# A change to a kernel

A Trainium2 kernel in raw Bass. Each change is traced through the code before it is run; then its result is given, and at the end why.

## The inputs

From the reference program:

~~~python
kernel_name = 'mk_conv_seq_d1_conv_nchw1024_r2_447b41'
_drawn_inputs = setup_inputs
def setup_inputs(seed: int=0):
    np.random.seed(seed)
    _w = jnp.asarray
    def _rec_inputs():
        import jax
        import jax.numpy as jnp
        _gk = jax.random.key(seed)
        x = -4.65e-05 + 0.9999 * jax.random.normal(jax.random.fold_in(_gk, 1), (8, 512, 32, 48), jnp.float32)
        return x
    x = _rec_inputs()
    def _L0_conv_setup():
        import jax, jax.numpy as jnp
        import numpy as np
        EPS = 1e-12
        key = jax.random.key(seed)
        k1, k2, k3, k4 = jax.random.split(key, 4)
        B, C, H, W_sp = (8, 512, 32, 48)
        N = 40
        x = jax.random.normal(k1, (B, C, H, W_sp), dtype=jnp.float32)
        centroids = jax.random.normal(k2, (N, C), dtype=jnp.float32)
        W = jax.random.normal(k3, (C, C), dtype=jnp.float32) * 0.02
        b = jax.random.normal(k4, (C,), dtype=jnp.float32) * 0.02
        return {'x': x, 'centroids': centroids, 'W': W, 'b': b}
    _L0_conv_all = _L0_conv_setup()
    _L0_conv_in = {k: v for k, v in _L0_conv_all.items() if k in ('centroids', 'W', 'b')}
    del _L0_conv_all
    return {'x': x, 'L0_conv_centroids': _L0_conv_in['centroids'], 'L0_conv_W': _L0_conv_in['W'], 'L0_conv_b': _L0_conv_in['b']}
def setup_inputs(seed=0):
    import zlib
    import numpy as np
    out = dict(_drawn_inputs(seed))
    spreads = {}
    factors = {}
    for name, (base, spread) in spreads.items():
        noise = np.random.default_rng([zlib.crc32(name.encode()), seed]).standard_normal(out[name].shape)
        drawn = base * np.exp(spread * noise) if base else spread * noise
        out[name] = jnp.asarray(drawn.astype(out[name].dtype))
    for name, factor in factors.items():
        out[name] = (out[name] * factor).astype(out[name].dtype)
    return out
~~~

## The kernel

This version passes the check below. Parts that the changes do not touch are left out, as marked.

~~~python
from contextlib import ExitStack
import numpy as np
import concourse.bass as bass
from concourse import mybir
F32 = mybir.dt.float32
F32R = mybir.dt.float32r
BF16 = mybir.dt.bfloat16
ALU = mybir.AluOpType
ACT = mybir.ActivationFunctionType
AXIS_X = mybir.AxisListType.X
P = 128
BATCH, C, HW, N = 8, 512, 32 * 48, 40
KC = C // P
UNIT = 512
PARTS = HW // UNIT
UNITS = BATCH * PARTS
TILES = UNIT // P
Q = 4
QT = UNIT // Q
BLK = 32
NPAD = 64
HALF = TILES // 2
COPIES = 3
USED = COPIES * N
NK = P
LAG = 2
LOW = P // 2
EPS = 1e-12
TAIL = UNITS - 1 - PARTS
SPLIT = 2
DIRECT = 3
TURNED = (PARTS + 1, PARTS + 2)
TURNS = ((PARTS + 1, (0,)), (PARTS + 1, (1,)), (PARTS + 1, (2, 3)), (PARTS + 2, (0, 1)), (PARTS + 2, (2, 3)))
KEPT = 5
def wait(eng, sem, value):
    if value > 0:
        eng.wait_ge(sem, value)
def y_on_vector(g, h):
    return g == 0 or (g == 1 or g >= TAIL) and h == 1
def low_on_vector(g, h):
    return (g == 1 or g >= TAIL) and h == 1
def made(on_vector, g, h):
    by_vector = sum(on_vector(*divmod(i, 2)) for i in range(2 * g + h + 1))
    return by_vector, 2 * g + h + 1 - by_vector
def split(g):
    return g > 2 * PARTS and g % PARTS < SPLIT
def splits(g):
    return sum(split(i) for i in range(g + 1))
def sum_order(b):
    return (0, 1, 2) if b == 0 else (1, 2, 0) if b == 1 else (2, 0, 1)
def by_vector(g):
    return sum(i not in TURNED for i in range(PARTS, g + 1))
def blocks_loaded(g):
    return sum(i not in TURNED and (g - i) % 2 == 0 for i in range(PARTS, g + 1))
def folded(g):
    return max(0, g + 1 - DIRECT)
def build(nc, x, cent, w, bias, out):
    ctx = ExitStack()
    with ctx:
        def sb(name, shape, dt):
            return ctx.enter_context(nc.sbuf_tensor(name, shape, dt))
        def ps(name, shape):
            return ctx.enter_context(nc.psum_tensor(name, shape, F32))
        def sem(name):
            return ctx.enter_context(nc.semaphore(name))
        X = [sb(f"x{j}", [P, KC, HW], F32) for j in range(2)]
        XS = [sb(f"xs{j}", [P, C // BLK, QT], F32) for j in range(2)]
        XT = sb("xt", [P, PARTS, TILES, C], F32)
        XR = sb("xr", [P, SPLIT, TILES, C], F32)
        Z = [sb(f"z{j}", [P, KC, UNIT], F32) for j in range(2)]
        SQ = sb("sq", [P, 2, UNIT], F32)
        upper_sum = sb("upper_sum", [LOW, UNIT], F32)
        SHL = sb("shl", [P, UNIT], F32R)
        YH = [sb(f"yh{j}", [P, KC, UNIT], F32R) for j in range(2)]
        YL = [sb(f"yl{j}", [P, KC, UNIT], F32R) for j in range(2)]
        WH = sb("wh", [P, KC, C], F32R)
        WL = sb("wl", [P, KC, C], F32R)
        OUT = [sb(f"o{j}", [P, KC, UNIT], F32) for j in range(2)]
# ... lines 79 to 84 left out
        part = sb("part", [NK, C], BF16)
        G = sb("g", [NK, C], BF16)
        cols = sb("cols", [P, 6], F32)
# ... lines 88 to 93 left out
        bcol = sb("bcol", [P, KC], F32)
# ... lines 95 to 99 left out
        cstat = sb("cstat", [P, 7], F32)
        Wraw = OUT[0]
        select0 = OUT[1][:, 0, 0:NK]
        select_rows = select0[:, 0:USED].rearrange("p (r n) -> p r n", r=COPIES)
        craw, csq = SQ[:, 0, :], SQ[:, 1, :]
        column_tiles = (slice(0, N), slice(NPAD, NPAD + N))
        main, gat, fa = ps("main", [P, 2, UNIT]), ps("gat", [P, 2, UNIT]), ps("fa", [P, 2, UNIT])
        al, sumP = ps("al", [P, UNIT]), ps("sump", [P, UNIT])
        simP = [fa[:, 0, 0:256], fa[:, 1, 0:256], fa[:, 0, 256:512]]
        simT = fa[:, :, :].rearrange("p a (s h n) -> p (a s h) n", h=2, n=NPAD)[:, 0:PARTS * TILES, 0:N]
        first = fa[:, 1, 384:384 + PARTS * TILES]
        ohP = fa[:, :, :].rearrange("p a n -> p (a n)").bitcast(BF16)
        def mean(b):
            return al[0:NK, :] if b == 0 else fa[0:NK, 0, :]
        first_in = [[sem(f"first_in{u}_{k}") for k in range(KC)] for u in range(PARTS)]
        x_in = [[sem(f"x_in{j}_{u}") for u in range(PARTS)] for j in range(2)]
        xs_in = [sem(f"xs_in{j}") for j in range(2)]
        w_in, b_in = sem("w_in"), sem("b_in")
        c_in = [sem(f"c_in{j}") for j in range(2)]
        out_done = [sem(f"out_done{j}") for j in range(2)]
        warm_done = sem("warm_done")
        ones_done, const_done, ident_done = sem("ones_done"), sem("const_done"), sem("ident_done")
        cT_ps, cT_done, norm_step = sem("ct_ps"), sem("ct_done"), sem("norm_step")
        wT_ps, wh_done, wl_done = sem("wt_ps"), sem("wh_done"), sem("wl_done")
        xp_done, xe_dve, xe_act = sem("xp_done"), sem("xe_dve"), sem("xe_act")
        sims_done, simS_done, simT_done = sem("sims_done"), sem("sims_kept"), sem("simt_done")
        arg_step, oh_done, oh3_done = sem("arg_step"), sem("oh_done"), sem("oh3_done")
        ohP_done, ohT_in, ohT_done = sem("ohp_done"), sem("oht_in"), sem("oht_done")
        tr_done, c_done, cop_done = sem("tr_done"), sem("c_done"), sem("cop_done")
        sumsH_done, sumsL_done = sem("sumsh_done"), sem("sumsl_done")
        rc_step, mean_step, rest_step, g_ready = sem("rc_step"), sem("mean_step"), sem("rest_step"), sem("g_ready")
        gat_done, z_done, sq_done = sem("gat_done"), sem("z_done"), sem("sq_done")
        pair_done, s_done, sh_done, sl_done = sem("pair_done"), sem("s_done"), sem("sh_done"), sem("sl_done")
        rest1_done, rest2_done = sem("rest1_done"), sem("rest2_done")
        upper_done, fold_done = sem("upper_done"), sem("fold_done")
        two_done, four_done = sem("two_done"), sem("four_done")
        one_done, exp_done, za_done = sem("one_done"), sem("exp_done"), sem("za_done")
        y_pool, y_dve, hi_done = sem("y_pool"), sem("y_dve"), sem("hi_done")
        lo_pool, lo_dve = sem("lo_pool"), sem("lo_dve")
        main_done, relu_done = sem("main_done"), sem("relu_done")
        x_rows = x.rearrange("b (k p) s -> b p k s", p=P)
        x_blocks = x.rearrange("b (m j) s -> b j m s", j=BLK)
        out_rows = out.rearrange("b (k p) s -> b p k s", p=P)
        block = ctx.enter_context(nc.Block())
        def wT(k):
            return (gat[:, 0, :], gat[:, 1, :], main[:, 0, :], main[:, 1, :])[k]
        def span(g):
            return slice(g % PARTS * UNIT, (g % PARTS + 1) * UNIT)
        def pair(h):
            return slice(2 * h, 2 * h + 2)
        def banks(g, h):
            return main if g < LAG and h == 1 else gat
        def squares(g, h):
            if g < DIRECT:
                return (OUT[0][:, :, :], OUT[1][:, :, :], XR[:, 0, :, :])[g][:, pair(h), :]
            return SQ[:, :, :] if h == 0 else gat[:, :, :]
        def turn_bank(tiles):
            first_tile = tiles[0] % HALF
            return (gat, main)[tiles[0] // HALF][:, first_tile:first_tile + len(tiles), :]
        def halfword(words, which):
            return words.rearrange("p t c -> p (t c)").bitcast(BF16).rearrange("p (c w) -> p c w", w=2)[:, :, which]
        def plain(g):
            return g < PARTS or g in TURNED
        def wait_onehot(eng, b):
            if b == 0:
                eng.wait_ge(ohT_done, 1)
            else:
                eng.wait_ge(ohT_in, 16 * b)
        def wait_y(eng, g, h):
            by_vector, by_pool = made(y_on_vector, g, h)
            if y_on_vector(g, h):
                eng.wait_ge(y_dve, by_vector)
            else:
                eng.wait_ge(y_pool, by_pool)
        def wait_low(eng, g, h):
            by_vector, by_pool = made(low_on_vector, g, h)
            if low_on_vector(g, h):
                eng.wait_ge(lo_dve, by_vector)
            else:
                eng.wait_ge(lo_pool, by_pool)
        @block.sync
        def _(sp):
            def load_x(g):
                b, u = divmod(g, PARTS)
                if b >= 2:
                    for h in range(2):
                        wait_y(sp, g - 2 * PARTS, h)
                sp.dma_start(X[b % 2][:, :, span(g)], x_rows[b, :, :, span(g)]).then_inc(x_in[b % 2][u], 16)
            def load_xs(g):
                if blocks_loaded(g) > 1:
                    wait(sp, tr_done, by_vector(g - 2))
                for q in range(Q):
                    at = g % PARTS * UNIT + q * QT
                    sp.dma_start(XS[g % 2][q * BLK:(q + 1) * BLK, :, :], x_blocks[g // PARTS, :, :, at:at + QT]
                                 ).then_inc(xs_in[g % 2], 16)
            def transpose_onehot(b):
                sp.wait_ge(oh3_done, b + 1)
                wait(sp, gat_done, 2 * PARTS * (b - 1))
                sp.dma_start_transpose(ohT[b % 2][:, :].rearrange("n (s i) -> n s i", i=P),
                                       oh3[:, :, :].rearrange("p s n -> p (s n)")).then_inc(ohT_in, 16)
            def store(g):
                sp.wait_ge(relu_done, KC * (g + 1))
                sp.dma_start(out_rows[g // PARTS, :, :, span(g)], OUT[g % 2][:, :, :]).then_inc(out_done[g % 2], 16)
            sp.dma_start(craw[column_tiles[0], :], cent).then_inc(c_in[0], 16)
            for u in range(PARTS):
                for k in range(KC):
                    sp.dma_start(X[0][:, k, span(u)], x_rows[0, :, k, span(u)]).then_inc(first_in[u][k], 16)
                    if (u, k) == (0, 1):
                        sp.dma_start(craw[column_tiles[1], :], cent).then_inc(c_in[1], 16)
            sp.dma_start(Wraw[:, :, :], w.rearrange("(k p) c -> p k c", p=P)).then_inc(w_in, 16)
            with nc.allow_non_contiguous_dma(reason="512 bias values, once"):
                sp.dma_start(bcol[:, :], bias.rearrange("(k p) -> p k", p=P)).then_inc(b_in, 16)
            load_x(3)
            load_x(4)
            load_x(5)
            load_xs(3)
            load_xs(6)
            transpose_onehot(1)
            load_xs(7)
            load_x(6)
            load_x(7)
            load_xs(8)
            for g in range(PARTS, UNITS):
                store(g - 3)
                if g + 5 < UNITS:
                    load_x(g + 5)
                if g % PARTS == 1 and g // PARTS + 1 < BATCH:
                    transpose_onehot(g // PARTS + 1)
                if g + 6 < UNITS:
                    load_xs(g + 6)
            store(UNITS - 3)
            store(UNITS - 2)
            g = UNITS - 1
            for o in range(KC):
                sp.wait_ge(relu_done, KC * g + o + 1)
                sp.dma_start(out[BATCH - 1, o * P:(o + 1) * P, span(g)], OUT[g % 2][:, o, :]
                             ).then_inc(out_done[g % 2], 16)
            sp.wait_ge(out_done[1 - g % 2], 16 * (UNITS // 2))
            sp.wait_ge(out_done[g % 2], 16 * (UNITS // 2 - 1 + KC))
        @block.gpsimd
        def _(pool):
            pool.memset(ones[:, :].bitcast(F32), 1.0).then_inc(ones_done, 1)
            pool.memset(ident[:, :], 0.0).then_inc(ident_done, 1)
            pool.memset(select0, 0.0).then_inc(ident_done, 1)
            pool.memset(below2[:, :], 0.0).then_inc(ident_done, 1)
            pool.memset(below3[:, :], 0.0).then_inc(ident_done, 1)
            pool.wait_ge(ident_done, 4)
            pool.affine_select(out=ident[:, :], in_=ident[:, :], compare_op=ALU.not_equal, fill=1.0,
                               base=0, pattern=[[-1, P]], channel_multiplier=1).then_inc(ident_done, 1)
            pool.affine_select(out=select_rows, in_=select_rows, compare_op=ALU.not_equal, fill=1.0,
                               base=0, pattern=[[0, COPIES], [-1, N]], channel_multiplier=1).then_inc(ident_done, 1)
            for m, rows in ((below2, N), (below3, 2 * N)):
                pool.affine_select(out=m[:, :], in_=m[:, :], compare_op=ALU.is_gt, fill=-1.0,
                                   base=rows, pattern=[[0, 1]], channel_multiplier=-1).then_inc(const_done, 1)
            pool.wait_ge(ident_done, 6)
            pool.affine_select(out=select_rows, in_=select_rows, compare_op=ALU.not_equal, fill=1.0,
                               base=-NPAD, pattern=[[0, COPIES], [-1, N]], channel_multiplier=1
                               ).then_inc(ident_done, 1)
            pool.tensor_copy(identb[:, :], ident[:, :]).then_inc(const_done, 1)
            pool.wait_ge(ident_done, 7)
            pool.tensor_copy(select[:, :], select0).then_inc(const_done, 1)
            def y_half(g, h):
                if y_on_vector(g, h):
                    return
                pool.wait_ge(za_done, 2 * g + h + 1)
                z = Z[g % 2][:, pair(h), :]
                pool.tensor_tensor(z, z, X[g // PARTS % 2][:, pair(h), span(g)], ALU.add).then_inc(y_pool, 1)
            def low_half(g, h):
                if low_on_vector(g, h):
                    return
                pool.wait_ge(hi_done, 2 * g + h + 1)
                wait(pool, main_done, KC * (g - 1))
                pool.tensor_tensor(YL[g % 2][:, pair(h), :], Z[g % 2][:, pair(h), :],
                                   YH[g % 2][:, pair(h), :].bitcast(F32), ALU.subtract).then_inc(lo_pool, 1)
            def first_rest(g):
                pool.wait_ge(tr_done, by_vector(g))
                xt = XT[:, g % PARTS, :, :]
                pool.tensor_tensor(XR[:, g % PARTS, :, :].rearrange("p t c -> p (t c)"),
                                   xt.rearrange("p t c -> p (t c)"), halfword(xt, 1), ALU.subtract
                                   ).then_inc(rest1_done, 1)
            def add_chunks(g):
                for h in range(2):
                    sq = squares(g, h)
                    pool.wait_ge(sq_done, 2 * g + h + 1)
                    pool.tensor_tensor(sq[:, 0, :], sq[:, 0, :], sq[:, 1, :], ALU.add).then_inc(two_done, 1)
                pool.wait_ge(two_done, 2 * g + 2)
                first_two, last_two = squares(g, 0)[:, 0, :], squares(g, 1)[:, 0, :]
                pool.tensor_tensor(first_two, first_two, last_two, ALU.add).then_inc(four_done, 1)
            add_chunks(0)
            add_chunks(1)
            for g in range(UNITS):
                y_half(g, 0)
                y_half(g, 1)
                low_half(g, 0)
                low_half(g, 1)
                if g + 5 < UNITS and split(g + 5):
                    first_rest(g + 5)
        @block.vector
        def _(dve):
            v_ = nc.vector
            def keep_transposed():
                dve.wait_ge(xp_done, 1)
                v_.tensor_copy(XT[:, 0, 0:HALF, :], gat[:, :, :]).then_inc(xe_dve, 1)
            def transpose_half(g, h):
                M = C // BLK
                blocks = slice(h * M // 2, (h + 1) * M // 2)
                if h == 0:
                    dve.wait_ge(xs_in[g % 2], 16 * Q * blocks_loaded(g))
                    dve.wait_ge(c_done, g // PARTS * PARTS)
                last = v_.transpose(XT[:, g % PARTS, :, :].rearrange("p t (m j) -> p m t j", j=BLK)[:, blocks, :, :],
                                    XS[g % 2][:, blocks, :])
                if h == 1:
                    last.then_inc(tr_done, 1)
            def second_rest(g):
                dve.wait_ge(rest1_done, splits(g))
                xr = XR[:, g % PARTS, :, :]
                v_.tensor_tensor(halfword(xr, 0), xr.rearrange("p t c -> p (t c)"), halfword(xr, 1), ALU.subtract
                                 ).then_inc(rest2_done, 1)
            def best_sims(b):
                dve.wait_ge(simT_done, b + 1)
                wait(dve, oh_done, b)
                v_.tensor_reduce(best[:, :], simT, AXIS_X, ALU.max).then_inc(arg_step, 1)
            def first_best(b):
                shape = [P, PARTS * TILES, N]
# ... lines 324 to 329 left out
                dve.wait_ge(arg_step, 4 * b + 3)
                v_.tensor_reduce(first, rank[:, :, :], AXIS_X, ALU.max).then_inc(arg_step, 1)
                dve.wait_ge(arg_step, 4 * b + 4)
                wait(dve, c_done, PARTS * b)
                wait(dve, oh3_done, b)
                v_.tensor_tensor(oh[:, :, 0:N], rank[:, :, :], first.unsqueeze(2).to_broadcast(shape), ALU.is_equal
                                 ).then_inc(oh_done, 1)
            def counts(b):
                dve.wait_ge(ohT_done, b + 1)
                wait(dve, g_ready, b)
                v_.tensor_scalar(count1[:, :], count[:, :], 1.0, None, ALU.max).then_inc(rc_step, 1)
                dve.wait_ge(rc_step, 2 * b + 1)
                v_.reciprocal(rcount[:, :], count1[:, :]).then_inc(rc_step, 1)
            def low_clusters(b):
                dve.wait_ge(sumsH_done, b + 1)
                wait(dve, cop_done, b)
                v_.tensor_tensor(sumsL[:, :], sumP[:, :], sumsH[:, :].bitcast(F32), ALU.subtract
                                 ).then_inc(sumsL_done, 1)
            def rest_of_mean(b):
                dve.wait_ge(mean_step, 2 * b + 2)
                v_.scalar_tensor_tensor(out=mean(b), in0=part[:, :], scalar=below2[:, :], in1=mean(b),
                                        op0=ALU.mult, op1=ALU.add).then_inc(rest_step, 1)
                dve.wait_ge(rest_step, 2 * b + 1)
                v_.tensor_copy(part[:, :], mean(b)).then_inc(rest_step, 1)
            def parts_of_mean(b):
                dve.wait_ge(rest_step, 2 * b + 2)
                wait(dve, gat_done, 2 * PARTS * b)
                v_.scalar_tensor_tensor(out=G[:, :], in0=part[:, :], scalar=below3[:, :], in1=mean(b),
                                        op0=ALU.mult, op1=ALU.add).then_inc(g_ready, 1)
            def delta(g, h):
                dve.wait_ge(gat_done, 2 * g + h + 1)
                if g >= 2:
                    wait_low(dve, g - 2, h)
                v_.tensor_tensor(Z[g % 2][:, pair(h), :], banks(g, h)[:, :, :],
                                 X[g // PARTS % 2][:, pair(h), span(g)], ALU.subtract).then_inc(z_done, 1)
            def add_chunks(g, h):
                sq = squares(g, h)
                dve.wait_ge(sq_done, 2 * g + h + 1)
                v_.tensor_tensor(sq[:, 0, :], sq[:, 0, :], sq[:, 1, :], ALU.add).then_inc(two_done, 1)
                if h == 1:
                    dve.wait_ge(two_done, 2 * g + 2)
                    first_two = squares(g, 0)[:, 0, :]
                    v_.tensor_tensor(first_two, first_two, sq[:, 0, :], ALU.add).then_inc(four_done, 1)
            def add_squares(g):
                upper = squares(g, 1)
                dve.wait_ge(sq_done, 2 * g + 2)
                v_.tensor_tensor(SQ[:, 0, :], SQ[:, 0, :], upper[:, 0, :], ALU.add).then_inc(pair_done, 1)
                v_.tensor_tensor(upper[:, 1, :], SQ[:, 1, :], upper[:, 1, :], ALU.add).then_inc(pair_done, 1)
                dve.wait_ge(pair_done, 2 * folded(g))
                wait(dve, za_done, 2 * g)
                v_.tensor_tensor(al[:, :], SQ[:, 0, :], upper[:, 1, :], ALU.add).then_inc(s_done, 1)
            def fold(g):
                dve.wait_ge(upper_done, folded(g))
                v_.tensor_tensor(al[0:LOW, :], upper_sum[:, :], al[0:LOW, :], ALU.add).then_inc(fold_done, 1)
            def low_sum(g):
                dve.wait_ge(sh_done, folded(g))
                v_.tensor_tensor(SHL[LOW:P, :], al[0:LOW, :], SHL[0:LOW, :].bitcast(F32), ALU.subtract
                                 ).then_inc(sl_done, 1)
            def scale(g, h):
                dve.wait_ge(exp_done, g + 1)
                z = Z[g % 2][:, pair(h), :]
                v_.tensor_tensor(z, z, al[:, :].unsqueeze(1).to_broadcast([P, 2, UNIT]), ALU.mult
                                 ).then_inc(za_done, 1)
            def y_half(g, h):
                if not y_on_vector(g, h):
                    return
                dve.wait_ge(za_done, 2 * g + h + 1)
                z = Z[g % 2][:, pair(h), :]
                v_.tensor_tensor(z, z, X[g // PARTS % 2][:, pair(h), span(g)], ALU.add).then_inc(y_dve, 1)
            def low_half(g, h):
                if not low_on_vector(g, h):
                    return
                dve.wait_ge(hi_done, 2 * g + h + 1)
                wait(dve, main_done, KC * (g - 1))
                v_.tensor_tensor(YL[g % 2][:, pair(h), :], Z[g % 2][:, pair(h), :],
                                 YH[g % 2][:, pair(h), :].bitcast(F32), ALU.subtract).then_inc(lo_dve, 1)
            def low_weights(k):
                dve.wait_ge(wh_done, k + 1)
                v_.tensor_tensor(WL[:, k, :], wT(k), WH[:, k, :].bitcast(F32), ALU.subtract).then_inc(wl_done, 1)
            v_.memset(cT[:, :, N:NPAD], 0.0).then_inc(cT_done, 1)
            v_.memset(cstat[:, 0:1], 1.0).then_inc(norm_step, 1)
            v_.memset(oh[:, :, :], 0.0).then_inc(const_done, 1)
            v_.memset(oh3[:, :, USED:NK], 0.0).then_inc(const_done, 1)
            for n in range(N):
                last = v_.memset(weight[:, n:n + 1], float(NPAD - n))
            last.then_inc(const_done, 1)
            dve.wait_ge(norm_step, 4)
            s = lambda c: cstat[:, c:c + 1]
            v_.tensor_scalar(s(2), s(1), EPS, None, ALU.max).then_inc(norm_step, 1)
            dve.wait_ge(norm_step, 5)
            v_.reciprocal(s(3), s(2)).then_inc(norm_step, 1)
            dve.wait_ge(norm_step, 6)
            v_.scalar_tensor_tensor(out=s(4), in0=s(0), scalar=s(3), in1=s(2),
                                    op0=ALU.mult, op1=ALU.add).then_inc(norm_step, 1)
            dve.wait_ge(norm_step, 7)
            v_.tensor_scalar(s(5), s(4), 0.5, EPS, ALU.mult, ALU.max).then_inc(norm_step, 1)
            dve.wait_ge(norm_step, 8)
            v_.reciprocal(s(6), s(5)).then_inc(norm_step, 1)
# ... lines 428 to 454 left out
            counts(1)
            delta(2, 0)
            y_half(1, 1)
            delta(2, 1)
            rest_of_mean(1)
            parts_of_mean(1)
            add_chunks(2, 0)
            low_half(1, 1)
            add_chunks(2, 1)
            transpose_half(6, 0)
            for g in range(PARTS, UNITS):
                b, p = divmod(g, PARTS)
                beside = b + 1 < BATCH
                delta(g, 0)
                if g == PARTS:
                    transpose_half(g + 3, 1)
                scale(g - 1, 0)
                scale(g - 1, 1)
                delta(g, 1)
                y_half(g - 1, 1)
                if beside and p < 2:
                    transpose_half(g + 4, 0)
                if beside and p == 2:
                    low_clusters(b + 1)
                    counts(b + 1)
# ... lines 480 to 492 left out
                if beside and p == 2:
                    parts_of_mean(b + 1)
                    if g + 4 < UNITS:
                        transpose_half(g + 4, 0)
                        transpose_half(g + 4, 1)
                if g + 3 < UNITS and split(g + 3):
                    second_rest(g + 3)
            g = UNITS - 1
            scale(g, 0)
            scale(g, 1)
            y_half(g, 1)
            low_half(g, 1)
        @block.scalar
        def _(act):
            a_ = nc.scalar
            def keep_transposed(u, half):
                act.wait_ge(xp_done, 2 * u + half + 1)
                a_.activation(XT[:, u, HALF * half:HALF * (half + 1), :], (gat, main)[half][:, :, :],
                              ACT.Copy).then_inc(xe_act, 1)
            def keep_turned(step):
                g, tiles = TURNS[step]
                act.wait_ge(xp_done, PARTS * 2 + step + 1)
                a_.activation(XT[:, g % PARTS, tiles[0]:tiles[-1] + 1, :], turn_bank(tiles), ACT.Copy
                              ).then_inc(xe_act, 1)
            def square(g, h):
                act.wait_ge(z_done, 2 * g + h + 1)
                if g < LAG:
                    act.wait_ge(wT_ps, KC)
                    act.wait_ge(const_done, 7)
                elif h == 0:
                    wait(act, s_done, folded(g - 1))
                a_.activation(squares(g, h), Z[g % 2][:, pair(h), :], ACT.Square).then_inc(sq_done, 1)
            def move_upper(g):
                act.wait_ge(s_done, folded(g))
                a_.activation(upper_sum[:, :], al[LOW:P, :], ACT.Copy).then_inc(upper_done, 1)
            def high_sum(g):
                act.wait_ge(fold_done, folded(g))
                wait(act, one_done, g)
                a_.activation(SHL[0:LOW, :], al[0:LOW, :], ACT.Copy).then_inc(sh_done, 1)
            def exp(g):
                act.wait_ge(one_done, g + 1)
                a_.activation(al[:, :], al[:, :], ACT.Exp, scale=-1.0 / C).then_inc(exp_done, 1)
            def high_half(g, h):
                wait_y(act, g, h)
                wait(act, main_done, KC * (g - 1))
                a_.activation(YH[g % 2][:, pair(h), :], Z[g % 2][:, pair(h), :], ACT.Copy).then_inc(hi_done, 1)
            def relu(g, o):
                if g < 0:
                    return
                act.wait_ge(main_done, KC * g + o + 1)
                if o == 0:
                    wait(act, out_done[g % 2], 16 * (g // 2))
                a_.activation(OUT[g % 2][:, o, :], main[:, o % 2, :], ACT.Relu, bias=bcol[:, o:o + 1]
                              ).then_inc(relu_done, 1)
            def copy_sims(g):
                b, u = divmod(g, PARTS)
                act.wait_ge(sims_done, g + 1)
                wait(act, simT_done, b)
                dst, src = simS[:, u, :, :].rearrange("p t s -> p (t s)"), simP[u]
                if not plain(g):
                    dst = simS[:, u, :, :].rearrange("p t (q i) -> p q t i", q=Q)
                    src = simP[u].rearrange("p (q t i) -> p q t i", q=Q, t=HALF)
                a_.activation(dst, src, ACT.Copy, scale=cstat[:, 6:7]).then_inc(simS_done, 1)
            def copy_onehot(b):
                act.wait_ge(oh_done, b + 1)
                if b > 0:
                    if b == 1:
                        act.wait_ge(ohP_done, 1)
                    else:
                        act.wait_ge(ohT_in, 16 * (b - 1))
                a_.activation(oh3[:, :, 0:USED].rearrange("p s (r n) -> p s r n", r=COPIES), oh[:, :, 0:N].unsqueeze(2).to_broadcast(
                    [P, PARTS * TILES, COPIES, N]), ACT.Copy).then_inc(oh3_done, 1)
            def evacuate_onehot():
                act.wait_ge(ohP_done, 1)
                a_.activation(ohT[0][:, :], ohP[0:NK, 0:HW], ACT.Copy, accum_out=count[:, :]
                              ).then_inc(ohT_done, 1)
            def count_onehot(b):
                wait_onehot(act, b)
                act.wait_ge(simT_done, b + 1)
                wait(act, g_ready, b)
                a_.activation(simS[:, :, :, :].rearrange("p u t s -> p (u t s)").bitcast(BF16)[0:NK, 0:HW],
                              ohT[b % 2][:, :], ACT.Copy, accum_out=count[:, :]).then_inc(ohT_done, 1)
            def copy_sums(b):
                act.wait_ge(c_done, PARTS * (b + 1))
                wait(act, cop_done, b)
                a_.activation(sumsH[:, :], sumP[:, :], ACT.Copy).then_inc(sumsH_done, 1)
            def scale_means(b):
                act.wait_ge(rc_step, 2 * b + 2)
                act.wait_ge(cop_done, b + 1)
                a_.activation(mean(b), mean(b), ACT.Copy, scale=rcount[:, :]).then_inc(mean_step, 1)
            def high_means(b):
                act.wait_ge(mean_step, 2 * b + 1)
                wait(act, g_ready, b)
                a_.activation(part[:, :], mean(b), ACT.Copy).then_inc(mean_step, 1)
            act.wait_ge(cT_done, 1)
            a_.activation(warm[:, :], cT[:, 0, N:N + 1], ACT.Exp).then_inc(warm_done, 1)
            act.wait_ge(norm_step, 1)
            act.wait_ge(cT_ps, 1)
            a_.activation(cT[:, :, 0:N], sumP[:, 0:KC * N].rearrange("p (k n) -> p k n", k=KC),
                          ACT.Copy).then_inc(cT_done, 1)
            for rows, loaded in zip(column_tiles, c_in):
                act.wait_ge(loaded, 16)
                a_.activation(csq[rows, :], craw[rows, :], ACT.Square, accum_out=cstat[rows, 0:1]
                              ).then_inc(norm_step, 1)
            act.wait_ge(norm_step, 3)
            a_.activation(cstat[:, 1:2], cstat[:, 0:1], ACT.Sqrt).then_inc(norm_step, 1)
            act.wait_ge(norm_step, 9)
            act.wait_ge(warm_done, 1)
            a_.activation(warm[:, :], cstat[:, 6:7], ACT.Exp).then_inc(warm_done, 1)
            def high_weights(k):
                act.wait_ge(wT_ps, k + 1)
                a_.activation(WH[:, k, :], wT(k), ACT.Copy).then_inc(wh_done, 1)
            copy_sims(0)
            copy_sims(1)
# ... lines 607 to 651 left out
            for g in range(PARTS, UNITS):
# ... lines 653 to 695 left out
                if beside and p == 1:
                    copy_onehot(b + 1)
            g = UNITS - 1
            relu(g - 2, 3)
            exp(g)
            relu(g - 1, 0)
            high_half(g, 0)
            relu(g - 1, 1)
            high_half(g, 1)
            relu(g - 1, 2)
            relu(g - 1, 3)
            for o in range(KC):
                relu(g, o)
        @block.tensor
        def _(pe):
            t_ = nc.tensor
            def similarities(g):
                b, u = divmod(g, PARTS)
                if b > 0:
                    pe.wait_ge(x_in[b % 2][u], 16 * ((b + 1) // 2))
                if b == 1:
                    pe.wait_ge(ohT_done, 1)
                wait(pe, g_ready, b if b > 1 else 0)
                if u == 2:
                    pe.wait_ge(simS_done, PARTS * b + 1)
                rows = X[b % 2]
                for k in range(KC):
                    if b == 0:
                        pe.wait_ge(first_in[u][k], 16)
                    for h in range(2):
# ... lines 726 to 730 left out
                        last = t_.matmul(simP[u][NPAD * h:NPAD * (h + 1), :], cT[:, k, :], toks,
                                         start=(k == 0), stop=(k == KC - 1))
                last.then_inc(sims_done, 1)
            def transpose_sims(b):
                pe.wait_ge(simS_done, PARTS * (b + 1))
                for u in range(PARTS):
                    for t in range(HALF):
                        s = u * HALF + t
                        last = t_.transpose(fa[:, s // 4, (s % 4) * P:(s % 4 + 1) * P], simS[:, u, t, :], ident[:, :])
                last.then_inc(simT_done, 1)
            def slot(u, t):
                return u * TILES + t
            def transpose_onehot():
                pe.wait_ge(oh3_done, 1)
                for s in range(PARTS * TILES):
                    last = t_.transpose(ohP[0:NK, s * P:(s + 1) * P], oh3[:, s, :], identb[:, :])
                last.then_inc(ohP_done, 1)
            def sum_clusters(b, u):
                opens, closes = u == sum_order(b)[0], u == sum_order(b)[-1]
                if opens:
                    pe.wait_ge(oh_done, b + 1)
                    wait(pe, sumsL_done, b)
                if PARTS * b + u in TURNED:
                    pe.wait_ge(xe_act, KEPT + 3 + 2 * TURNED.index(PARTS * b + u))
# ... lines 755 to 765 left out
                for t in range(HALF):
                    for i, x_part in enumerate(x_parts):
                        for h in range(2):
                            tile = HALF * h + t
                            last = t_.matmul(sumP[NPAD * h:NPAD * (h + 1), :], onehot[:, slot(u, tile), :],
                                             x_part[:, tile * C:(tile + 1) * C],
                                             start=(opens and t == 0 and i == 0),
                                             stop=(closes and t == HALF - 1 and i == len(x_parts) - 1))
                last.then_inc(c_done, 1)
            def add_halves(b):
                pe.wait_ge(sumsH_done, b + 1)
                pe.wait_ge(sumsL_done, b + 1)
                rows = select[:, :]
                t_.matmul(mean(b), rows, sumsH[:, :], start=True, stop=False)
                t_.matmul(mean(b), rows, sumsL[:, :], start=False, stop=True).then_inc(cop_done, 1)
            def gather(g, h):
                b = g // PARTS
# ... lines 783 to 801 left out
                for j in range(2):
                    k = 2 * h + j
                    last = t_.matmul(banks(g, h)[:, j, :], G[:, k * P:(k + 1) * P], toks, start=True, stop=True)
                last.then_inc(gat_done, 1)
            def sum_squares(g):
                pe.wait_ge(sh_done, folded(g))
                pe.wait_ge(sl_done, folded(g))
                t_.matmul(al[:, :], ones[:, :], SHL[:, :], start=True, stop=True).then_inc(one_done, 1)
            def sum_squares_direct(g):
                pe.wait_ge(four_done, g + 1)
                wait(pe, za_done, 2 * g)
                t_.matmul(al[:, :], ones[:, :].bitcast(F32), squares(g, 0)[:, 0, :], start=True, stop=True
                          ).then_inc(one_done, 1)
            def convolve(g, o, ks=range(KC)):
                if ks[0] == 0:
                    wait(pe, relu_done, KC * g + o - 1)
                rows = slice(o * P, (o + 1) * P)
                for k in ks:
                    if o == 0 and k % 2 == 0:
                        pe.wait_ge(hi_done, 2 * g + k // 2 + 1)
                        wait_low(pe, g, k // 2)
                    t_.matmul(main[:, o % 2, :], WH[:, k, rows], YH[g % 2][:, k, :], start=(k == 0), stop=False)
                    t_.matmul(main[:, o % 2, :], WH[:, k, rows], YL[g % 2][:, k, :], start=False, stop=False)
                    last = t_.matmul(main[:, o % 2, :], WL[:, k, rows], YH[g % 2][:, k, :], start=False,
                                     stop=(k == KC - 1))
                if ks[-1] == KC - 1:
                    last.then_inc(main_done, 1)
            def transpose_x(u, half):
                if (u, half) == (1, 0):
                    pe.wait_ge(xe_dve, 1)
                elif u > 0:
                    pe.wait_ge(xe_act, 2 * (u - 1) + half)
                for t in range(HALF):
                    at = u * UNIT + (HALF * half + t) * P
                    for k in range(KC):
                        last = t_.transpose((gat, main)[half][:, t, k * P:(k + 1) * P], X[0][:, k, at:at + P],
                                            ident[:, :])
                last.then_inc(xp_done, 1)
            def turn(step):
                g, tiles = TURNS[step]
# ... lines 842 to 847 left out
                for i, t in enumerate(tiles):
                    at = g % PARTS * UNIT + t * P
                    for k in range(KC):
                        last = t_.transpose(turn_bank(tiles)[:, i, k * P:(k + 1) * P], X[1][:, k, at:at + P],
                                            ident[:, :])
                last.then_inc(xp_done, 1)
            def keep_busy(times):
                for _ in range(times):
                    t_.matmul(al[:, 0:P], ones[:, :].bitcast(F32), ones[:, :].bitcast(F32), start=True, stop=True)
            pe.wait_ge(ones_done, 1)
            keep_busy(5)
            pe.wait_ge(ident_done, 5)
            pe.wait_ge(c_in[0], 16)
            for k in range(KC):
                last = t_.transpose(sumP[:, k * N:(k + 1) * N], craw[0:N, k * P:(k + 1) * P], ident[0:N, 0:N])
            last.then_inc(cT_ps, 1)
            keep_busy(2)
            pe.wait_ge(cT_done, 2)
            def transpose_weights(k):
                pe.wait_ge(w_in, 16)
                pe.wait_ge(xe_act, 4 if k < 2 else 5)
                for o in range(KC):
                    last = t_.transpose(wT(k)[:, o * P:(o + 1) * P], Wraw[:, o, k * P:(k + 1) * P], ident[:, :])
                last.then_inc(wT_ps, 1)
            def high_passes(ks):
                for o in range(2):
                    for k in ks:
                        for weights in (WH, WL):
                            t_.matmul(main[:, o, :], weights[:, k, o * P:(o + 1) * P], YH[0][:, k, :],
                                      start=(k == 0 and weights is WH), stop=False)
# ... lines 878 to 923 left out
            for h in range(2):
                wait_low(pe, 0, h)
                for o in range(2):
# ... lines 927 to 929 left out
                    if h == 1:
                        last.then_inc(main_done, 1)
            gather(2, 1)
            convolve(0, 2)
            convolve(0, 3)
            for g in range(PARTS, UNITS):
# ... lines 936 to 944 left out
                else:
# ... lines 946 to 951 left out
                        similarities(3 * b + 4)
                    if beside and p == 1:
                        similarities(3 * b + 5)
                convolve(g - LAG, 1)
                if beside and p == 1:
                    transpose_sims(b + 1)
                convolve(g - LAG, 2)
                convolve(g - LAG, 3)
                sum_squares(g)
            for g in range(UNITS - LAG, UNITS):
                for o in range(KC):
                    convolve(g, o)
def kernel(x, L0_conv_centroids, L0_conv_W, L0_conv_b):
    import concourse.bacc as bacc
    from concourse.bass_utils import run_bass_kernel_spmd
    nc = bacc.Bacc("TRN2", target_bir_lowering=False, num_devices=1, dynamic_dma_scratch_size=2048)
    x = np.asarray(x)
    shape = x.shape
    arrays = {
        "x": np.ascontiguousarray(x).reshape(BATCH, C, HW),
        "centroids": np.ascontiguousarray(L0_conv_centroids),
        "w": np.ascontiguousarray(L0_conv_W),
        "bias": np.ascontiguousarray(L0_conv_b),
    }
    args = [nc.dram_tensor(n, a.shape, F32, kind="ExternalInput").ap() for n, a in arrays.items()]
    out = nc.dram_tensor("out", (BATCH, C, HW), F32, kind="ExternalOutput").ap()
    build(nc, *args, out)
    got = run_bass_kernel_spmd(nc, [arrays], core_ids=[0])
    return got.results[0]["out"].reshape(shape)
~~~

## The check

Each version is built for the chip and then run in the instruction-level simulator with its race detector on. The run must end, and the outputs must be finite and agree with the reference within bounds. A version can fail by a data race, a semaphore race, a deadlock, NaN or inf, wrong values, a read of memory that it has not written, or a refusal by the build. The simulator fills memory that was never written with NaN and refuses most reads of bytes that still belong to an earlier tile.

## Change 1, to the kernel above

~~~diff
--- before.py
+++ after.py
@@ -109,13 +109,14 @@
         simT = fa[:, :, :].rearrange("p a (s h n) -> p (a s h) n", h=2, n=NPAD)[:, 0:PARTS * TILES, 0:N]
         first = fa[:, 1, 384:384 + PARTS * TILES]
         ohP = fa[:, :, :].rearrange("p a n -> p (a n)").bitcast(BF16)
+        second_half = gat[:, 0, 0:UNIT // 2]
         def mean(b):
             return al[0:NK, :] if b == 0 else fa[0:NK, 0, :]
         first_in = [[sem(f"first_in{u}_{k}") for k in range(KC)] for u in range(PARTS)]
         x_in = [[sem(f"x_in{j}_{u}") for u in range(PARTS)] for j in range(2)]
         xs_in = [sem(f"xs_in{j}") for j in range(2)]
         w_in, b_in = sem("w_in"), sem("b_in")
-        c_in = [sem(f"c_in{j}") for j in range(2)]
+        c_in = sem("c_in")
         out_done = [sem(f"out_done{j}") for j in range(2)]
         warm_done = sem("warm_done")
         ones_done, const_done, ident_done = sem("ones_done"), sem("const_done"), sem("ident_done")
@@ -136,7 +137,7 @@
         one_done, exp_done, za_done = sem("one_done"), sem("exp_done"), sem("za_done")
         y_pool, y_dve, hi_done = sem("y_pool"), sem("y_dve"), sem("hi_done")
         lo_pool, lo_dve = sem("lo_pool"), sem("lo_dve")
-        main_done, relu_done = sem("main_done"), sem("relu_done")
+        main_done, relu_done, last_done = sem("main_done"), sem("relu_done"), sem("last_done")
         x_rows = x.rearrange("b (k p) s -> b p k s", p=P)
         x_blocks = x.rearrange("b (m j) s -> b j m s", j=BLK)
         out_rows = out.rearrange("b (k p) s -> b p k s", p=P)
@@ -200,12 +201,10 @@
             def store(g):
                 sp.wait_ge(relu_done, KC * (g + 1))
                 sp.dma_start(out_rows[g // PARTS, :, :, span(g)], OUT[g % 2][:, :, :]).then_inc(out_done[g % 2], 16)
-            sp.dma_start(craw[column_tiles[0], :], cent).then_inc(c_in[0], 16)
+            sp.dma_start(craw[0:N, :], cent).then_inc(c_in, 16)
             for u in range(PARTS):
                 for k in range(KC):
                     sp.dma_start(X[0][:, k, span(u)], x_rows[0, :, k, span(u)]).then_inc(first_in[u][k], 16)
-                    if (u, k) == (0, 1):
-                        sp.dma_start(craw[column_tiles[1], :], cent).then_inc(c_in[1], 16)
             sp.dma_start(Wraw[:, :, :], w.rearrange("(k p) c -> p k c", p=P)).then_inc(w_in, 16)
             with nc.allow_non_contiguous_dma(reason="512 bias values, once"):
                 sp.dma_start(bcol[:, :], bias.rearrange("(k p) -> p k", p=P)).then_inc(b_in, 16)
@@ -230,12 +229,19 @@
             store(UNITS - 3)
             store(UNITS - 2)
             g = UNITS - 1
-            for o in range(KC):
+            for o in range(KC - 1):
                 sp.wait_ge(relu_done, KC * g + o + 1)
                 sp.dma_start(out[BATCH - 1, o * P:(o + 1) * P, span(g)], OUT[g % 2][:, o, :]
                              ).then_inc(out_done[g % 2], 16)
+            at, rows = span(g).start, slice((KC - 1) * P, C)
+            sp.wait_ge(relu_done, KC * UNITS)
+            sp.dma_start(out[BATCH - 1, rows, at:at + UNIT // 2], OUT[g % 2][:, KC - 1, 0:UNIT // 2]
+                         ).then_inc(out_done[g % 2], 16)
+            sp.wait_ge(last_done, 1)
+            sp.dma_start(out[BATCH - 1, rows, at + UNIT // 2:at + UNIT], OUT[g % 2][:, KC - 1, UNIT // 2:UNIT]
+                         ).then_inc(out_done[g % 2], 16)
             sp.wait_ge(out_done[1 - g % 2], 16 * (UNITS // 2))
-            sp.wait_ge(out_done[g % 2], 16 * (UNITS // 2 - 1 + KC))
+            sp.wait_ge(out_done[g % 2], 16 * (UNITS // 2 + KC))
         @block.gpsimd
         def _(pool):
             pool.memset(ones[:, :].bitcast(F32), 1.0).then_inc(ones_done, 1)
@@ -461,12 +467,12 @@
             add_chunks(2, 0)
             low_half(1, 1)
             add_chunks(2, 1)
-            transpose_half(6, 0)
             for g in range(PARTS, UNITS):
                 b, p = divmod(g, PARTS)
                 beside = b + 1 < BATCH
                 delta(g, 0)
                 if g == PARTS:
+                    transpose_half(g + 3, 0)
                     transpose_half(g + 3, 1)
                 scale(g - 1, 0)
                 scale(g - 1, 1)
@@ -502,6 +508,9 @@
             scale(g, 1)
             y_half(g, 1)
             low_half(g, 1)
+            dve.wait_ge(main_done, KC * UNITS + 1)
+            v_.tensor_scalar(OUT[g % 2][:, KC - 1, UNIT // 2:UNIT], second_half, bcol[:, KC - 1:KC], 0.0, ALU.add,
+                             ALU.max).then_inc(last_done, 1)
         @block.scalar
         def _(act):
             a_ = nc.scalar
@@ -536,13 +545,13 @@
                 wait_y(act, g, h)
                 wait(act, main_done, KC * (g - 1))
                 a_.activation(YH[g % 2][:, pair(h), :], Z[g % 2][:, pair(h), :], ACT.Copy).then_inc(hi_done, 1)
-            def relu(g, o):
+            def relu(g, o, cols=slice(0, UNIT)):
                 if g < 0:
                     return
                 act.wait_ge(main_done, KC * g + o + 1)
                 if o == 0:
                     wait(act, out_done[g % 2], 16 * (g // 2))
-                a_.activation(OUT[g % 2][:, o, :], main[:, o % 2, :], ACT.Relu, bias=bcol[:, o:o + 1]
+                a_.activation(OUT[g % 2][:, o, cols], main[:, o % 2, cols], ACT.Relu, bias=bcol[:, o:o + 1]
                               ).then_inc(relu_done, 1)
             def copy_sims(g):
                 b, u = divmod(g, PARTS)
@@ -590,9 +599,9 @@
             act.wait_ge(cT_ps, 1)
             a_.activation(cT[:, :, 0:N], sumP[:, 0:KC * N].rearrange("p (k n) -> p k n", k=KC),
                           ACT.Copy).then_inc(cT_done, 1)
-            for rows, loaded in zip(column_tiles, c_in):
-                act.wait_ge(loaded, 16)
-                a_.activation(csq[rows, :], craw[rows, :], ACT.Square, accum_out=cstat[rows, 0:1]
+            act.wait_ge(c_in, 16)
+            for rows in column_tiles:
+                a_.activation(csq[rows, :], craw[0:N, :], ACT.Square, accum_out=cstat[rows, 0:1]
                               ).then_inc(norm_step, 1)
             act.wait_ge(norm_step, 3)
             a_.activation(cstat[:, 1:2], cstat[:, 0:1], ACT.Sqrt).then_inc(norm_step, 1)
@@ -704,8 +713,9 @@
             high_half(g, 1)
             relu(g - 1, 2)
             relu(g - 1, 3)
-            for o in range(KC):
+            for o in range(KC - 1):
                 relu(g, o)
+            relu(g, KC - 1, slice(0, UNIT // 2))
         @block.tensor
         def _(pe):
             t_ = nc.tensor
@@ -812,20 +822,18 @@
                 wait(pe, za_done, 2 * g)
                 t_.matmul(al[:, :], ones[:, :].bitcast(F32), squares(g, 0)[:, 0, :], start=True, stop=True
                           ).then_inc(one_done, 1)
-            def convolve(g, o, ks=range(KC)):
-                if ks[0] == 0:
-                    wait(pe, relu_done, KC * g + o - 1)
+            def convolve(g, o, cols=slice(0, UNIT)):
+                wait(pe, relu_done, KC * g + o - 1)
                 rows = slice(o * P, (o + 1) * P)
-                for k in ks:
+                tile = main[:, o % 2, cols] if cols.start == 0 else second_half
+                for k in range(KC):
                     if o == 0 and k % 2 == 0:
                         pe.wait_ge(hi_done, 2 * g + k // 2 + 1)
                         wait_low(pe, g, k // 2)
-                    t_.matmul(main[:, o % 2, :], WH[:, k, rows], YH[g % 2][:, k, :], start=(k == 0), stop=False)
-                    t_.matmul(main[:, o % 2, :], WH[:, k, rows], YL[g % 2][:, k, :], start=False, stop=False)
-                    last = t_.matmul(main[:, o % 2, :], WL[:, k, rows], YH[g % 2][:, k, :], start=False,
-                                     stop=(k == KC - 1))
-                if ks[-1] == KC - 1:
-                    last.then_inc(main_done, 1)
+                    t_.matmul(tile, WH[:, k, rows], YH[g % 2][:, k, cols], start=(k == 0), stop=False)
+                    t_.matmul(tile, WH[:, k, rows], YL[g % 2][:, k, cols], start=False, stop=False)
+                    last = t_.matmul(tile, WL[:, k, rows], YH[g % 2][:, k, cols], start=False, stop=(k == KC - 1))
+                last.then_inc(main_done, 1)
             def transpose_x(u, half):
                 if (u, half) == (1, 0):
                     pe.wait_ge(xe_dve, 1)
@@ -857,11 +865,11 @@
             pe.wait_ge(ones_done, 1)
             keep_busy(5)
             pe.wait_ge(ident_done, 5)
-            pe.wait_ge(c_in[0], 16)
+            pe.wait_ge(c_in, 16)
             for k in range(KC):
                 last = t_.transpose(sumP[:, k * N:(k + 1) * N], craw[0:N, k * P:(k + 1) * P], ident[0:N, 0:N])
             last.then_inc(cT_ps, 1)
-            keep_busy(2)
+            keep_busy(1)
             pe.wait_ge(cT_done, 2)
             def transpose_weights(k):
                 pe.wait_ge(w_in, 16)
@@ -958,9 +966,12 @@
                 convolve(g - LAG, 2)
                 convolve(g - LAG, 3)
                 sum_squares(g)
-            for g in range(UNITS - LAG, UNITS):
-                for o in range(KC):
-                    convolve(g, o)
+            for o in range(KC):
+                convolve(UNITS - 2, o)
+            for o in range(KC - 1):
+                convolve(UNITS - 1, o)
+            for half in range(2):
+                convolve(UNITS - 1, KC - 1, slice(half * UNIT // 2, (half + 1) * UNIT // 2))
 def kernel(x, L0_conv_centroids, L0_conv_W, L0_conv_b):
     import concourse.bacc as bacc
     from concourse.bass_utils import run_bass_kernel_spmd
~~~

### Trace

1. Hunks in order.
 - `second_half = gat[:, 0, 0:UNIT // 2]`: new name on gat bank 0, 256 columns.
 - `c_in` becomes a single semaphore; `last_done` is new.
 - SP: centroids go only to `craw[0:N, :]`; the second load is gone.
 - SP tail: the last 128-row block is stored as two half-width DMAs, with a new final `out_done` total.
 - DVE: `transpose_half(6, 0)` moves behind `delta(3, 0)`.
 - DVE tail: a `tensor_scalar` reads gat and `bcol` and writes half of `OUT[1][:, 3]`.
 - ACT: `relu` gains `cols`; both centroid squares read `craw[0:N]`; the last relu covers 256 columns.
 - PE: `convolve` loses `ks` and gains `cols`; the `c_in` wait changes; `keep_busy(2)` becomes 1; the last convolution is split.

2. Centroid norms. Is any partition of `craw` read without being written? SP writes partitions 0..39. ACT runs `act.wait_ge(c_in, 16)` and then twice `craw[0:N, :]`, with outputs `csq[0:40]` and `csq[64:104]`. PE transposes `craw[0:N, ...]` after the same 16. No printed line now reads `craw[64:104]`. The only `c_in` increment is one DMA of 16, so the wait is met only by the full landing.

3. Does the second square take a legal shape? Input starts at partition 0, output and accumulator at 64, 40 partitions each. ScalarE already moves lanes in `upper_sum[:, :], al[LOW:P, :]`, from 64 to 0, in a version that ran, which shows that ScalarE's input and output starts can differ. The accumulator `cstat[64:104, 0:1]` has the output's start. The values equal the old ones because both loads came from `cent`. `norm_step` still gets memset 1 plus two squares, 3 in all, as `act.wait_ge(norm_step, 3)` wants. Rows outside the two ranges keep the memset's 1.0.

4. `keep_busy(1)` removes one matmul into `al[:, 0:P]`. It has no semaphore increment, and its result is overwritten by later `start=True` groups on al. No count depends on it.

5. Moved transpose: can the new place deadlock? `transpose_half(6, 0)` waits `xs_in[0]` at 64 × `blocks_loaded(6)`. From i in 3, 6 (4 and 5 are turned) with even distance to 6, only 6 counts, so 64; `load_xs(6)` gives it. It also waits c_done 6. Now `delta(3, 0)` precedes it and waits gat_done 7. What might need the transpose before gather(3, 0)? Only h == 1 increments `tr_done`, and that half already stood after `delta(3, 0)`. SP's `load_xs(8)` waits tr_done `by_vector(6)` = 2, from the same unmoved place. So no semaphore value is reached later in DVE program order than it was. Gather's own waits are partly left out, but no increment between the two places has changed.

6. Is the half-0 write to XT slot 0 still ordered? It waits c_done 6, so the sums of batches 0 and 1 are finished; its two halves cover different `blocks`. The later consumer relies on `tr_done`, posted by the second half. DVE completion of half 0 before half 1 is the relation of the loop's later trips also; `transpose_half(g + 4, 0)` then `(g + 4, 1)` stand adjacent at p == 2. Both are VectorE, a strict FIFO queue by the Trainium skill's ScalarE/VectorE queue description, and neither reads the other's output.

7. `convolve` without `ks`. For full width `cols.start == 0`, so the tile is `main[:, o % 2, 0:512]` and the three matmuls per k are as before. The wait on relu_done is now unconditional, which is what `ks[0] == 0` gave for the default range. Calls in left-out lines cannot be checked; the printed ones pass only g and o, except the split last one, which also passes `cols`.

8. Last unit, g = 23. Convolve o = 0, 1, 2 raise main_done to 95. Half 0 waits relu_done 92 + 3 − 1 = 94, meaning relu(23, 1) has read main bank 1, then writes `main[:, 1, 0:256]` and posts 96. Half 1 writes `second_half` and posts 97. ACT's final relu waits 92 + 3 + 1 = 96 and reads only `main[:, 1, 0:256]`. DVE waits `KC * UNITS + 1` = 97. Counts agree.

9. Is gat bank 0 free when half 1 writes? For g = 23, `squares(23, 1)` is gat: ACT writes it, DVE reads both banks in `add_squares`. PE's `sum_squares(23)` waits `sh_done`, which follows `fold_done`, `upper_done` and `s_done`; the s_done add itself waits `pair_done`, both adds over gat. The last convolutions follow on PE. All gat accesses precede the write.

10. Bank conflicts at the end: ACT reads main bank 1 while PE writes gat bank 0, then DVE reads gat bank 0 after 97, the last PE instruction. The Trainium skill's PSUM page makes different banks safe. The `start` flag clears a whole bank's bits, as that page says: main bank 1 and gat bank 0 each hold one group then, so nothing is lost.

11. Operands of the new `tensor_scalar`: one PSUM tensor input of 256 fp32, a `[P, 1]` fp32 pointer from `bcol`, an immediate 0.0, add then max; output in SBUF. The Trainium skill's VectorE page allows such a scalar beside an immediate. The value is max(conv + bias, 0), the Relu.

12. Who orders DVE against the load of `bcol`? No b_in wait on DVE is printed; the one on ACT is in left-out lines. The chain is main_done 97, PE's relu_done 94, and ACT's relus, which read the same `bcol`. So whatever orders ACT's bias read reaches DVE.

13. Is `OUT[1][:, 3, 256:512]` free for DVE? store(21) read it. `relu(23, 0)` waits out_done[1] ≥ 16 × 11 = 176, and stores of 1, 3, ..., 21 are 11, so all must be done. relu_done 94 follows that wait in ACT's order, then PE, then main_done 97, then DVE. ACT's last relu writes columns 0..255 only.

14. Final stores. Three full blocks wait relu_done 93, 94, 95; the first half waits 96; the second waits last_done 1. The total on out_done[1] is 16 × (11 + 3 + 2) = 256; the wait is 16 × (12 + 4) = 256. out_done[0] has 12 stores, 192, unchanged. Column ranges at..at+256 and at+256..at+512 tile the span once.

15. Weighing. No count, bank or ownership fault was found. The riskiest new access is DVE's write into `OUT[1]` and its read of gat; both close through `dve.wait_ge(main_done, KC * UNITS + 1)` and PE's relu_done wait. Residual doubt lies in the square with shifted partitions and in left-out `convolve` calls. The forecast is a pass.

Verdict before the run: it passes the check (chance of passing: 90 in 100).

### Result

The version passed the check. It also gave the right result on a Trainium2 chip.

## Why change 1 passed

A near version failed with a data race:

~~~text
PsumBankConflict: PSUM bank conflict (core 0): Activation READ(main) and the earlier PE WRITE(main) both use PSUM bank 1, partitions 0-31, and nothing orders them: the earlier instruction is PE instruction #1842 and engine Activation is only synchronized with PE instructions through #1830.
Prior Instruction I-4700 :  PE Matmult out=[dt.float32@main_set+768:[[1024, 128], [1, 256]]] in=[dt.float32r@yh1_set+1792:[[2048, 128], [1, 256]], dt.float32r@wl_set+1920:[[2048, 128], [1, 128]]] start_tensor_calc=False stop_tensor_calc=True tile_size=(128, 128) tile_position=(0, 0)  update:S[main_done]++1
[cut]
~~~

From that version to this one (the hunks that bear on the fault; one other is left out):

~~~diff
--- before.py
+++ after.py
@@ -110,4 +110,5 @@
         first = fa[:, 1, 384:384 + PARTS * TILES]
         ohP = fa[:, :, :].rearrange("p a n -> p (a n)").bitcast(BF16)
+        second_half = gat[:, 0, 0:UNIT // 2]
         def mean(b):
             return al[0:NK, :] if b == 0 else fa[0:NK, 0, :]
@@ -509,8 +509,7 @@
             y_half(g, 1)
             low_half(g, 1)
-            cols = slice(UNIT - UNIT // 4, UNIT)
             dve.wait_ge(main_done, KC * UNITS + 1)
-            v_.tensor_scalar(OUT[g % 2][:, KC - 1, cols], main[:, (KC - 1) % 2, cols], bcol[:, KC - 1:KC], 0.0,
-                             ALU.add, ALU.max).then_inc(last_done, 1)
+            v_.tensor_scalar(OUT[g % 2][:, KC - 1, UNIT // 2:UNIT], second_half, bcol[:, KC - 1:KC], 0.0, ALU.add,
+                             ALU.max).then_inc(last_done, 1)
         @block.scalar
         def _(act):
@@ -547,8 +546,8 @@
                 wait(act, main_done, KC * (g - 1))
                 a_.activation(YH[g % 2][:, pair(h), :], Z[g % 2][:, pair(h), :], ACT.Copy).then_inc(hi_done, 1)
-            def relu(g, o, cols=slice(0, UNIT), part=0):
+            def relu(g, o, cols=slice(0, UNIT)):
                 if g < 0:
                     return
-                act.wait_ge(main_done, KC * g + o + 1 + part)
+                act.wait_ge(main_done, KC * g + o + 1)
                 if o == 0:
                     wait(act, out_done[g % 2], 16 * (g // 2))
@@ -718,5 +717,4 @@
                 relu(g, o)
             relu(g, KC - 1, slice(0, UNIT // 2))
-            relu(g, KC - 1, slice(UNIT // 2, UNIT - UNIT // 4), 1)
         @block.tensor
         def _(pe):
@@ -827,5 +825,6 @@
             def convolve(g, o, cols=slice(0, UNIT)):
                 wait(pe, relu_done, KC * g + o - 1)
-                rows, tile = slice(o * P, (o + 1) * P), main[:, o % 2, cols]
+                rows = slice(o * P, (o + 1) * P)
+                tile = main[:, o % 2, cols] if cols.start == 0 else second_half
                 for k in range(KC):
                     if o == 0 and k % 2 == 0:
~~~

The easy place to break is the split of the last block: ACT reads the first half of the result while PE computes the second. The line that keeps it right is `tile = main[:, o % 2, cols] if cols.start == 0 else second_half`, with `second_half = gat[:, 0, 0:UNIT // 2]`.

The near version had `tile = main[:, o % 2, cols]` for both halves. Its message names a PE write at `main_set+768`, which is 512 + 256: bank 1, columns 256 to 511. ACT was synchronized through #1830 and the write is #1842, 12 instructions later, or 4 values of k times 3 matmuls: the last of the second half. The reader is likely `relu(g, KC - 1, slice(0, UNIT // 2))`, which waits only for main_done 96. The columns are disjoint, but bank and partitions are shared. The skill's PSUM page says ordering is needed by bank × quadrant, not by address, and the message applies that by bank and partitions.

Now ACT reads main bank 1 while PE writes gat bank 0, and DVE reads gat after main_done 97. Gat is free because `sum_squares(23)` stands earlier on PE and its waits lead back through `s_done` to the adds over gat. The near version's ACT and DVE reads of main bank 1, both released at 97, were likely a second conflict; that pair is also gone.

The trace in hindsight. The forecast was right. Step 10 decided it, by placing ACT on main bank 1 and PE on gat bank 0; step 9 supplied the freedom of gat. Recounted: relu_done 94 before the last convolutions, main_done 96 and 97, out_done[1] 16 × (11 + 3 + 2) = 256. Step 15 names the write to `OUT[1]` and the read of gat as riskiest, while the near version shows the bank under ACT's read to be the sharper risk; step 10 had closed it. Steps 5, 7, 9 and 12 leaned in part on left-out lines: gather's waits, other `convolve` calls, the place of `add_squares`, and the `b_in` wait. The pass settles these for the simulator, as it does the shifted-partition square of step 3; the separate chip run gave the right result.

To carry over. When a PSUM result is split so that one engine reads the first part while PE writes the next, check that the parts lie in different banks, or at least in different quadrants, not only in different columns. Then check that the new bank's earlier readers and writers are ordered before the write.
